# A change to a kernel

A Trainium2 kernel in raw Bass. Each change is traced through the code before it is run; then its result is given, and at the end why.

## The inputs

From the reference program:

~~~python
kernel_name = 'mk_adj_preln_d1_adj_256_1eaeac'
_drawn_inputs = setup_inputs
def setup_inputs(seed: int = 0):
    np.random.seed(seed)
    _w = jnp.asarray
    def _rec_inputs():
        import jax
        import jax.numpy as jnp
        _gk = jax.random.key(seed)
        x = -0.0005207 + 1.001 * jax.random.normal(jax.random.fold_in(_gk, 1), (8, 2048, 256), jnp.float32)
        _w = (1.0 + jnp.arange(2048, dtype=jnp.float32)) ** -0.5
        _w = _w / _w.mean()
        _pij = jnp.clip(0.00390625 * _w[:, None] * _w[None, :], 0.0, 1.0)
        _a = jax.random.uniform(jax.random.fold_in(_gk, 2), (8, 2048, 2048)) < _pij
        adj = _a.astype(jnp.int32)
        return x, adj
    x, adj = _rec_inputs()
    def _L0_gnn_setup():
        import jax, jax.numpy as jnp
        import numpy as np
        B, N, D = (8, 1024, 256)
        H, HO = (4, 64)
        T = 5
        NEG = -1000000000.0
        EPS = 1e-06
        key = jax.random.key(seed)
        ks = jax.random.split(key, 6)
        nodes_embed = jax.random.normal(ks[0], (B, N, D), dtype=jnp.float32)
        node_adj = jax.random.randint(ks[1], (B, N, N), 0, T + 1)
        W = jax.random.normal(ks[2], (H, D, HO), dtype=jnp.float32) * (1.0 / np.sqrt(D))
        a_src = jax.random.normal(ks[3], (H, T, HO), dtype=jnp.float32) * 0.1
        a_dst = jax.random.normal(ks[4], (H, T, HO), dtype=jnp.float32) * 0.1
        bias = jnp.zeros((H, HO), dtype=jnp.float32)
        ln_gamma = jnp.ones((H, HO), dtype=jnp.float32)
        ln_beta = jnp.zeros((H, HO), dtype=jnp.float32)
        return {'nodes_embed': nodes_embed, 'node_adj': node_adj, 'W': W, 'a_src': a_src, 'a_dst': a_dst, 'bias': bias, 'ln_gamma': ln_gamma, 'ln_beta': ln_beta}
    _L0_gnn_all = _L0_gnn_setup()
    _L0_gnn_in = {k: v for k, v in _L0_gnn_all.items() if k in ('W', 'a_src', 'a_dst', 'bias', 'ln_gamma', 'ln_beta', )}
    del _L0_gnn_all
    return {
        "x": x,
        "adj": adj,
        "L0_gnn_W": _L0_gnn_in["W"],
        "L0_gnn_a_src": _L0_gnn_in["a_src"],
        "L0_gnn_a_dst": _L0_gnn_in["a_dst"],
        "L0_gnn_bias": _L0_gnn_in["bias"],
        "L0_gnn_ln_gamma": _L0_gnn_in["ln_gamma"],
        "L0_gnn_ln_beta": _L0_gnn_in["ln_beta"],
    }
def setup_inputs(seed=0):
    import zlib
    import numpy as np
    out = dict(_drawn_inputs(seed))
    spreads = {'L0_gnn_bias': (0.0, 0.1), 'L0_gnn_ln_gamma': (1.0, 0.2), 'L0_gnn_ln_beta': (0.0, 0.1)}
    factors = {}
    for name, (base, spread) in spreads.items():
        noise = np.random.default_rng([zlib.crc32(name.encode()), seed]).standard_normal(out[name].shape)
        drawn = base * np.exp(spread * noise) if base else spread * noise
        out[name] = jnp.asarray(drawn.astype(out[name].dtype))
    for name, factor in factors.items():
        out[name] = (out[name] * factor).astype(out[name].dtype)
    return out
~~~

## The kernel

This version passes the check below. Parts that the changes do not touch are left out, as marked.

~~~python
from contextlib import ExitStack
import concourse.bass as bass
from concourse import mybir
P = 128
HEADS, HEAD_DIM, TYPES = 4, 64, 5
DIM = HEADS * HEAD_DIM
KC = DIM // P
AUG = HEAD_DIM + 1
PROJ = 2 * HEADS * TYPES
SRC, DST = 0, HEADS * TYPES
GCOLS = HEADS * 4 * AUG
UNIT_TILES = 4
UNIT = UNIT_TILES * P
# ... lines 14 to 17 left out
START = 24
def done(n):
    return n + START + 1
def freed(n, depth):
    return n + START + 1 - depth
# ... lines 23 to 29 left out
AX = mybir.AxisListType
def build(nc, x, adj, W, a_src, a_dst, bias, gamma, beta, out):
    batches, nodes, _ = x.shape
    tiles = nodes // P
    all_tiles = batches * tiles
    units = all_tiles // UNIT_TILES
    batch_units = tiles // UNIT_TILES
    groups = tiles // 4
# ... lines 38 to 40 left out
    h_dram = nc.dram_tensor("h_rows", (batches * nodes, DIM), F32).ap()
    uv_dram = nc.dram_tensor("uv_rows", (batches * nodes, GCOLS), F16).ap()
    score_dram = nc.dram_tensor("score_rows", (batches * nodes, PROJ), F32).ap()
    scoreT_dram = nc.dram_tensor("score_cols", (PROJ, batches * nodes), F32).ap()
    hsum_dram = nc.dram_tensor("h_sum", (batches, 2 * HEADS * AUG), F16).ap()
    keep = ExitStack()
    with keep:
        def sb(stack, name, shape, dt):
            return stack.enter_context(nc.sbuf_tensor(name, shape, dt))
        def ps(stack, name, shape, dt):
            return stack.enter_context(nc.psum_tensor(name, shape, dt))
        def sem(stack, name):
            return stack.enter_context(nc.semaphore(name))
# ... lines 54 to 59 left out
        neg_d = sb(keep, "neg_d", [P, batches * HEADS * tiles], F32)
# ... lines 61 to 65 left out
        with ExitStack() as early:
            wx = sb(early, "wx", [P, KC, DIM + PROJ], F32)
            setup_block(nc, sb, ps, sem, W, a_src, a_dst, bias, gamma, beta, wx, ident16, ident32,
                        bias_b, gamma_b, beta_b, eps, extremes, sum_aa)
            rows_block(nc, sb, ps, sem, batches, tiles, groups, x_rows, wx, ident32, rho, neg_d,
                       eps, extremes, h_dram, uv_dram, score_dram, scoreT_dram, hsum_dram)
        edges_block(nc, sb, ps, sem, batches, tiles, units, batch_units, x_rows, adj_rows, out_rows,
# ... lines 73 to 75 left out
        general_block(nc, sb, ps, sem, batches, tiles, all_tiles, x_rows, adj_rows, out_rows, h_dram,
                      score_dram, scoreT_dram, ident32, bias_b, gamma_b, beta_b, eps, verdict)
def setup_block(nc, sb, ps, sem, W, a_src, a_dst, bias, gamma, beta, wx, ident16, ident32,
                bias_b, gamma_b, beta_b, eps, extremes, sum_aa):
    with ExitStack() as s:
        a_t = sb(s, "a_t", [P, HEADS // 2, PROJ], F32)
# ... lines 82 to 88 left out
        with nc.Block() as block:
            @block.sync
            def _(sp):
                for h in range(HEADS):
                    sp.dma_start(wx[:, :, h * HEAD_DIM:(h + 1) * HEAD_DIM],
                                 W[h].rearrange("(k p) e -> p k e", p=P)).then_inc(loaded, 16)
                sp.wait_ge(a_clear, 1)
                for first, a in ((SRC, a_src), (DST, a_dst)):
                    for h in range(HEADS):
                        row, col = (h % 2) * HEAD_DIM, first + h * TYPES
                        with nc.allow_non_contiguous_dma(reason="1280 numbers, once"):
                            sp.dma_start(a_t[row:row + HEAD_DIM, h // 2, col:col + TYPES],
# ... lines 101 to 120 left out
            def _(pe):
# ... lines 122 to 130 left out
                for k in range(KC):
                    for pair in range(HEADS // 2):
                        last = nc.tensor.matmul(v_ps[:, k, 0:PROJ], w_t[:, pair, k, :],
# ... lines 134 to 137 left out
            def _(dve):
                dve.wait_ge(transposed, 1)
                nc.vector.tensor_copy(w_t[:], w_ps[:]).then_inc(w_ready, 1)
                dve.wait_ge(projected, 1)
                nc.vector.tensor_copy(wx[:, :, DIM:DIM + PROJ], v_ps[:, :, 0:PROJ])
def rows_block(nc, sb, ps, sem, batches, tiles, groups, x_rows, wx, ident32, rho, neg_d, eps,
               extremes, h_dram, uv_dram, score_dram, scoreT_dram, hsum_dram):
# ... lines 145 to 152 stand in the diff
        score = [sb(s, f"score{q}", [P, tiles, PROJ], F32) for q in (0, 1)]
        scoreT = [sb(s, f"scoreT{q}", [PROJ, span], F32) for q in (0, 1)]
        stats = sb(s, "stats", [P, tiles, 6], F32)
        mean_var = sb(s, "mean_var", [P, tiles, 2], F32)
        deviation = sb(s, "deviation", [P, tiles], F32)
        rstd = [sb(s, f"rstd{q}", [P, tiles], F32) for q in (0, 1)]
        shift = [sb(s, f"shift{q}", [P, tiles], F32) for q in (0, 1)]
        normed = [sb(s, f"normed{i}", [P, DIM], F32) for i in range(4)]
        normed_t = [sb(s, f"normed_t{i}", [P, KC, 4 * P], F32) for i in (0, 1)]
        u_exp = sb(s, "u_exp", [P, tiles, HEADS], F32)
        v_exp = sb(s, "v_exp", [P, tiles, HEADS], F32)
        whole = [sb(s, f"whole{i}", [P, HEADS, 2 * AUG], F32) for i in range(4)]
# ... lines 165 to 171 stand in the diff
        sum_ps = ps(s, "sum_ps", [P, 512], F32)
        ones_made = sem(s, "ones_made")
        stats_done, mv_done, dev_done = sem(s, "stats_done"), sem(s, "mv_done"), sem(s, "dev_done")
        rstd_done, shift_done = sem(s, "rstd_done"), sem(s, "shift_done")
# ... lines 176 to 184 stand in the diff
        sum_stored, passed = sem(s, "sum_stored"), sem(s, "passed")
        STORES = HEADS + 2
        def lagging(b, q, slot, lag, slots):
            if slot >= lag:
                return None if isinstance(b, int) and b == batches else (b, q, slot - lag)
            return None if isinstance(b, int) and b == 0 else (b - 1, 1 - q, slot - lag + slots)
        def all_batches(engine, slots_of_batch):
            for q in (0, 1):
                slots_of_batch(q, q)
            if steps > 2:
                with engine.Fori(1, steps - 1) as i:
                    for q in (0, 1):
                        slots_of_batch(2 * i + q, q)
            if steps > 1:
                for q in (0, 1):
                    slots_of_batch(batches - 2 + q, q)
            slots_of_batch(batches, 0)
        def is_at(b, last):
            return isinstance(b, int) and b == last
        with nc.Block() as block:
            @block.gpsimd
# ... lines 206 to 212 stand in the diff
                nc.gpsimd.memset(ones[:], 1.0)
# ... lines 214 to 225 stand in the diff
                    rows = x_rows[bass.ds(b * span, span), :].rearrange("(t p) d -> p t d", p=P)
                    sp.dma_start(xt[q][:], rows).then_inc(x_loaded[q], 16)
                def store_uv(b, g):
                    sp.wait_ge(lo_done, done(tiles * b + 4 * g + 3))
                    four = uv_dram[bass.ds(b * span + g * 4 * P, 4 * P), :]
                    sp.dma_start(four.rearrange("(t p) c -> p t c", p=P),
                                 parts[g % 2][:].rearrange("p t h l e -> p t (h l e)")
                                 ).then_inc(uv_stored[g % 2], 16)
                def store_rows(b, q):
                    rows = bass.ds(b * span, span)
                    sp.wait_ge(h_copied, done(tiles * b + tiles - 1))
                    for h in range(HEADS):
                        cols = slice(h * HEAD_DIM, (h + 1) * HEAD_DIM)
                        sp.dma_start(h_dram[rows, cols].rearrange("(t p) e -> p t e", p=P),
                                     haug[q][:, :, h, 0:HEAD_DIM]).then_inc(rows_stored[q], 16)
                    sp.wait_ge(e_copied, done(tiles * b + tiles - 1))
                    sp.dma_start(score_dram[rows, :].rearrange("(t p) c -> p t c", p=P),
                                 score[q][:]).then_inc(rows_stored[q], 16)
                    wait_apart(sp, sT_copied, done(groups * b + groups - 1), passed)
                    sp.dma_start(scoreT_dram[:, rows], scoreT[q][:]).then_inc(rows_stored[q], 16)
                def store_sum(b):
                    sp.wait_ge(sum_copied, done(b))
                    sp.dma_start(hsum_dram[bass.ds(b, 1), :], hsum[:].rearrange("o l c -> o (l c)")
                                 ).then_inc(sum_stored, 16)
                def slots(b, q):
                    if not (is_at(b, batches - 1) or is_at(b, batches)):
                        sp.wait_ge(normed_done, done(tiles * b - 1))
                        load(b + 1, 1 - q)
                    if not is_at(b, 0):
                        store_uv(b - 1, 0)
                        store_rows(b - 1, 1 - q)
                        store_uv(b - 1, 1)
                        store_sum(b - 1)
                        for g in range(2, groups):
                            store_uv(b - 1, g)
                load(0, 0)
                all_batches(sp, slots)
                for q in (0, 1):
                    sp.wait_ge(rows_stored[q], 16 * (START + STORES * steps))
                    sp.wait_ge(uv_stored[q], 16 * (START + batches * groups // 2))
                sp.wait_ge(sum_stored, 16 * (START + batches))
            @block.scalar
            def _(act):
                def take_deviation(b):
                    act.wait_ge(mv_done, done(b))
                    act.wait_ge(rstd_done, freed(b, 1))
                    nc.scalar.activation(deviation[:], mean_var[:, :, 1], ACT.Sqrt,
                                         bias=eps[:, 0:1]).then_inc(dev_done, 1)
                def norm(b, q, t):
                    if t == 0:
                        act.wait_ge(shift_done, done(b))
                    act.wait_ge(transposed, freed(pairs * b + t // 2, 2))
                    nc.scalar.activation(normed[t % 4][:], xt[q][:, t, :], ACT.Relu,
                                         scale=rstd[q][:, t:t + 1], bias=shift[q][:, t:t + 1]
                                         ).then_inc(normed_done, 1)
                def copy_h(b, q, t):
                    if t == 0:
                        act.wait_ge(rows_stored[q], 16 * (b // 2 * STORES + START))
                        act.wait_ge(sum_made, freed(b, 2))
                    act.wait_ge(h_made, done(tiles * b + t))
                    nc.scalar.activation(
# ... lines 287 to 292 stand in the diff
                    for first, scale, to in (
                            (DST, 1.0, u_exp[:, t:t + 4, :]), (DST, 0.01, v_exp[:, t:t + 4, :]),
                            (SRC, 0.99, rho[:, bass.ds(b * tiles + t, 4), :])):
                        last = nc.scalar.activation(
                            to, score[q][:, t:t + 4, first:first + HEADS * TYPES:TYPES], ACT.Exp,
                            scale=scale)
                    last.then_inc(exps_done, 1)
                def split_hi(b, q, t):
                    if t % 4 == 0:
                        act.wait_ge(uv_stored[t // 4 % 2], 16 * (groups // 2 * b + t // 8 + START))
                    act.wait_ge(whole_done, done(tiles * b + t))
                    nc.scalar.activation(parts[t // 4 % 2][:, t % 4, :, 0, :],
                                         whole[t % 4][:], ACT.Copy).then_inc(hi_done, 1)
                def slots(b, q):
                    for t in range(tiles):
                        if not is_at(b, batches):
                            norm(b, q, t)
# ... lines 310 to 315 stand in the diff
                        at_hi = lagging(b, q, t, HI_LAG, tiles)
                        if at_hi:
                            split_hi(*at_hi)
                        if t == tiles - 2 and not (is_at(b, batches - 1) or is_at(b, batches)):
                            take_deviation(b + 1)
                take_deviation(0)
                all_batches(act, slots)
            @block.tensor
            def _(pe):
                def transpose_pair(b, r):
                    pe.wait_ge(normed_done, done(tiles * b + 2 * r + 1))
                    pe.wait_ge(t_copied, freed(pairs * b + r, 2))
# ... lines 328 to 333 left out
                def product(b, t):
                    pe.wait_ge(t_copied, done(pairs * b + t // 2))
                    pe.wait_ge(e_copied, freed(tiles * b + t, 4))
                    for k in range(KC):
                        last = nc.tensor.matmul(
                            h_ps[t % 4][:, 0:DIM + PROJ],
                            normed_t[t // 4 % 2][:, k, t % 4 * P:(t % 4 + 1) * P],
                            wx[:, k, :], start=k == 0, stop=k == KC - 1)
                    last.then_inc(h_made, 1)
                def scores_across(b, g):
                    pe.wait_ge(sT_copied, freed(groups * b + g, 1))
                    for k in range(KC):
                        last = nc.tensor.matmul(sT_ps[0:PROJ, :], wx[:, k, DIM:DIM + PROJ],
# ... lines 347 to 361 stand in the diff
                            transpose_pair(b, r)
                        at_h = lagging(b, q, r, PRODUCT_LAG, pairs)
                        if at_h:
                            for t in (2 * at_h[2], 2 * at_h[2] + 1):
# ... lines 366 to 375 stand in the diff
            def _(dve):
                def take_stats(b, q, t):
                    if t == 0:
                        dve.wait_ge(x_loaded[q], 16 * done(b // 2))
                    for one in range(t, t + 4):
                        last = nc.vector.bn_stats(stats[:, one, :], xt[q][:, one, :])
                    last.then_inc(stats_done, 1)
                def take_mean_var(b, t):
                    wait_apart(dve, stats_done, done(groups * b + t // 4), passed)
                    for one in range(t, t + 4):
                        last = nc.vector.bn_aggr(mean_var[:, one, :], stats[:, one, :])
                    if t == tiles - 4:
                        last.then_inc(mv_done, 1)
                def invert_deviation(b, q):
                    dve.wait_ge(dev_done, done(b))
                    dve.wait_ge(normed_done, freed(tiles * b, tiles + 1))
# ... lines 392 to 397 left out
                def copy_transposed(b, r):
                    g = r // 2
                    dve.wait_ge(transposed, done(pairs * b + r))
                    dve.wait_ge(sT_made, freed(groups * b + g, 2))
                    nc.vector.tensor_copy(normed_t[g % 2][:, :, r % 2 * 2 * P:(r % 2 + 1) * 2 * P],
                                          t_ps[r % 2][:]).then_inc(t_copied, 1)
                def copy_score(b, q, t):
                    if t == 0:
                        dve.wait_ge(rows_stored[q], 16 * (b // 2 * STORES + START))
# ... lines 407 to 416 stand in the diff
                    dve.wait_ge(lo_done, freed(tiles * b + t, 4))
                    for n, factor in ((0, u_exp), (1, v_exp)):
                        last = nc.vector.scalar_tensor_tensor(
                            out=whole[t % 4][:, :, n * AUG:(n + 1) * AUG], in0=haug[q][:, t, :, :],
# ... lines 421 to 446 stand in the diff
                            score[q][:, :, first:first + HEADS * TYPES:TYPES].rearrange("p t h -> p h t"),
# ... lines 448 to 454 stand in the diff
                    inside = not is_at(b, batches)
                    next_too = inside and not is_at(b, batches - 1)
# ... lines 457 to 481 stand in the diff
                            if r >= 3 and r - 3 < groups:
                                take_mean_var(b + 1, 4 * (r - 3))
                            if r == pairs - 1:
                                invert_deviation(b + 1, 1 - q)
                    if next_too:
                        take_shift(b + 1, 1 - q)
                for g in range(groups):
                    take_stats(0, 0, 4 * g)
                for g in range(groups):
# ... lines 491 to 493 left out
                all_batches(dve, slots)
def edges_block(nc, sb, ps, sem, batches, tiles, units, batch_units, x_rows, adj_rows, out_rows,
# ... lines 496 to 504 left out
    with ExitStack() as s:
# ... lines 506 to 510 left out
        uv = sb(s, "uv", [P, 2 * tiles, HEADS, 4 * AUG], F16)
        hsum = sb(s, "hsum_b", [P, 2 * 2 * HEADS * AUG], F16)
# ... lines 513 to 515 left out
        seg = [sb(s, f"seg{i}", [P, UNIT_TILES, 4 * AUG], F32) for i in (0, 1)]
        av = [sb(s, f"av{i}", [P, UNIT_TILES, HEADS, AUG], F32) for i in (0, 1)]
        both = sb(s, "both", [P, UNIT_TILES, 2 * AUG], F32)
        num = sb(s, "num", [P, UNIT_TILES, AUG], F32)
        rden = sb(s, "rden", [P, UNIT_TILES], F32)
        o = sb(s, "o", [P, UNIT_TILES, HEAD_DIM], F32)
        sq = sb(s, "sq", [P, UNIT_TILES, HEAD_DIM], F32)
# ... lines 523 to 545 left out
        def over(t, n=HEAD_DIM):
            return t.unsqueeze(2).to_broadcast([P, UNIT_TILES, n])
        def row_of_head(row, h):
            cols = row[:, h * HEAD_DIM:(h + 1) * HEAD_DIM]
            return cols.unsqueeze(1).to_broadcast([P, UNIT_TILES, HEAD_DIM])
        with nc.Block() as block:
            @block.gpsimd
            def _(pool):
                for one in (cast_done, a_turned, at_done, unit_ready, degree_done, lone_done, av_made,
                            av_copied, step_done, masks_done, m_made, chunk_used, m_copied, folded,
                            av_used, h_used, centred, squared, var_done, dev_done, y_based, y_done):
                    pool.sem_inc(one, START)
                for one in (*edge_loaded, *own_loaded, *s_loaded, *y_stored, uv_loaded):
                    pool.sem_inc(one, 16 * START)
                with pool.Fori(0, units // 2) as i:
                    for q in (0, 1):
                        pool.wait_ge(own_loaded[q], 16 * (2 * i + 2 + START))
                        nc.gpsimd.tensor_tensor(y[q][:], y[q][:],
                                                beta_b[:].unsqueeze(1).to_broadcast([P, UNIT_TILES, DIM]),
                                                ALU.add).then_inc(y_based, 1)
            @block.sync
            def _(sp):
# ... lines 568 to 575 left out
                def load_uv(g):
                    q, part = g // batch_units % 2, g % batch_units
                    rows = uv_dram[bass.ds(g % units * UNIT, UNIT), :]
                    to = uv[:, bass.ds(q * tiles + part * UNIT_TILES, UNIT_TILES), :, :]
                    sp.dma_start(to.rearrange("p t h c -> p t (h c)"),
                                 rows.rearrange("(t p) c -> p t c", p=P)).then_inc(uv_loaded, 16)
                    width = 2 * HEADS * AUG // batch_units
                    row = hsum_dram[bass.ds(g // batch_units % batches, 1), bass.ds(part * width, width)]
# ... lines 584 to 590 left out
                def unit(k, q, first):
                    sp.wait_ge(m_made, done(k // batch_units * tiles * UNIT_TILES - 1))
                    sp.wait_ge(uv_loaded, 16 * (2 * (k + batch_units) + START))
                    load_uv(k + batch_units)
                    sp.wait_ge(h_used, freed(HEADS * k, HEADS + 1))
                    sp.dma_start(h_own[q][:], unit_rows(h_dram, k)).then_inc(own_loaded[q], 16)
                    sp.wait_ge(y_stored[q], 16 * (k // 2 + START))
# ... lines 598 to 618 left out
                with sp.Fori(1, units // 2) as i:
# ... lines 620 to 622 left out
                for q in (0, 1):
                    sp.wait_ge(y_stored[q], 16 * (START + units // 2))
            @block.scalar
            def _(act):
                def cast(m, slot):
                    act.wait_ge(edge_loaded[slot], 16 * done(m // 2))
                    act.wait_ge(a_turned, freed(2 * m + 1, 4))
                    nc.scalar.activation(a_row[slot][:].rearrange("p t c -> p (t c)"), edge[slot][:],
                                         ACT.Copy, accum_out=degree[:, bass.ds(m, 1)]
                                         ).then_inc(cast_done, 1)
                def take_at(m, parity, it, half):
                    if it == 0 and half == 0:
                        act.wait_ge(masks_done, freed(chunks * m, chunks * HEADS + 1))
# ... lines 636 to 641 left out
                def mark_lone(n, slot):
                    act.wait_ge(degree_done, done(n))
                    act.wait_ge(av_made, freed(n, 2))
                    nc.scalar.activation(lone[slot][:], ident16[:], ACT.Relu, bias=neg_degree[slot][:]
                                         ).then_inc(lone_done, 1)
                def take_av(n, parity, it):
                    if it == 0:
                        act.wait_ge(av_used, freed(n, HEADS + 1))
                    act.wait_ge(av_made, done(n))
                    nc.scalar.activation(av[parity][:, it, :, :].rearrange("p h e -> p (h e)"),
                                         av_ps[it % 2][:, 0:HEADS * AUG], ACT.Copy
                                         ).then_inc(av_copied, 1)
                def compare(p, parity, h, c):
# ... lines 655 to 658 left out
                    act.wait_ge(masks_done, freed(chunks * p + c, chunks))
# ... lines 660 to 664 left out
                def take_products(p, h, it):
                    act.wait_ge(m_made, done(UNIT_TILES * p + it))
                    if it == 0:
                        act.wait_ge(folded, freed(p, 2))
                    src = m_ps[it][:, 0:4 * AUG].rearrange("p (l u e) -> p l u e", l=2, u=2)
                    dst = seg[h % 2][:, it, :].rearrange("p (l u e) -> p l u e", l=2, u=2)
                    nc.scalar.activation(dst[:, :, 0, :], src[:, :, 0, :], ACT.Copy,
                                         scale=rho[:, bass.ds(p // HEADS * UNIT_TILES + it, 1), h])
                    nc.scalar.activation(dst[:, :, 1, :], src[:, :, 1, :], ACT.Copy
# ... lines 674 to 677 left out
                def head_deviation(g):
                    act.wait_ge(var_done, done(g))
                    nc.scalar.activation(stat[:, 2, :], stat[:, 1, :], ACT.Sqrt, bias=eps[:, 1:2],
                                         scale=1.0 / HEAD_DIM).then_inc(dev_done, 1)
# ... lines 682 to 715 left out
                if passes > 2 * body:
                    with act.Fori(1, passes // body - 1) as r:
# ... lines 718 to 724 left out
            def _(pe):
                def transpose(m, i, half):
                    if half == 0:
                        pe.wait_ge(cast_done, done(m))
                    pe.wait_ge(at_done, freed(2 * m + half, 2))
# ... lines 730 to 733 left out
                def multiply_a(n, i, q):
                    parity, it = i // UNIT_TILES % 2, i % UNIT_TILES
                    pe.wait_ge(av_copied, freed(n, 2))
                    pe.wait_ge(at_done, done(2 * n + 1))
                    out = av_ps[it % 2][:, 0:HEADS * AUG]
                    for j in range(tiles):
                        for part in (0, 1):
                            v = slice((2 * part + 1) * AUG, (2 * part + 2) * AUG)
# ... lines 742 to 745 left out
                    for part in (0, 1):
                        first = (2 * q + part) * HEADS * AUG
                        last = nc.tensor.matmul(out, lone[it % 2][:], hsum[:, first:first + HEADS * AUG],
                                                start=False, stop=part == 1)
                    last.then_inc(av_made, 1)
                def multiply_m(p, i, it, q):
                    h = i % HEADS
                    pe.wait_ge(m_copied, freed(UNIT_TILES * p + it, UNIT_TILES))
                    for j in range(tiles):
                        if it == 0 and j % 4 == 0:
                            pe.wait_ge(masks_done, done(chunks * p + j // 4))
                        last = nc.tensor.matmul(m_ps[it][:, 0:4 * AUG],
# ... lines 758 to 766 left out
                pe.wait_ge(uv_loaded, 16 * (2 * batch_units + START))
                for n in range(AV_AHEAD):
                    multiply_a(n, n, 0)
                with pe.Fori(0, batches // 2) as r:
                    for i in range(2 * tiles):
# ... lines 772 to 779 left out
                        if (i + AV_AHEAD) % tiles == 0:
                            pe.wait_ge(uv_loaded, 16 * (2 * batch_units * (2 * r + q + 2) + START))
# ... lines 782 to 784 left out
            def _(dve):
# ... lines 786 to 790 left out
                def finish_steps(g, i):
# ... lines 792 to 795 left out
                    def fold_parts():
                        dve.wait_ge(m_copied, done(UNIT_TILES * g + UNIT_TILES - 1))
                        nc.vector.tensor_tensor(both[:], seg[h % 2][:, :, 0:2 * AUG],
                                                seg[h % 2][:, :, 2 * AUG:4 * AUG], ALU.add
                                                ).then_inc(folded, 1)
                    def add_av():
# ... lines 802 to 804 left out
                        nc.vector.tensor_tensor(num[:], both[:, :, 0:AUG], av[parity][:, :, h, :], ALU.add
                                                ).then_inc(av_used, 1)
                    def subtract_mv():
                        dve.wait_ge(av_used, done(g))
                        nc.vector.tensor_tensor(num[:], num[:], both[:, :, AUG:2 * AUG], ALU.subtract
                                                ).then_inc(fin_step, 1)
                    def invert():
                        own(1)
                        nc.vector.reciprocal(rden[:], num[:, :, HEAD_DIM]).then_inc(fin_step, 1)
                    def divide():
                        own(2)
                        nc.vector.tensor_tensor(o[:], num[:, :, 0:HEAD_DIM], over(rden[:]), ALU.mult
                                                ).then_inc(fin_step, 1)
                    def add_bias():
                        own(3)
                        nc.vector.tensor_tensor(o[:], o[:], row_of_head(bias_b, h), ALU.add
                                                ).then_inc(fin_step, 1)
                    def relu_add_h():
                        own(4)
                        if h == 0:
                            dve.wait_ge(own_loaded[parity], 16 * (2 * (g // body) + 2 + START))
                        nc.vector.scalar_tensor_tensor(
                            out=o[:], in0=o[:], scalar=0.0,
                            in1=h_own[parity][:, :, h * HEAD_DIM:(h + 1) * HEAD_DIM],
                            op0=ALU.max, op1=ALU.add).then_inc(h_used, 1)
                    def head_sum():
                        dve.wait_ge(h_used, done(g))
                        nc.vector.tensor_reduce(stat[:, 0, :], o[:], axis=AX.X, op=ALU.add
                                                ).then_inc(fin_step, 1)
                    def centre():
                        own(5)
                        nc.vector.scalar_tensor_tensor(out=o[:], in0=over(stat[:, 0, :]),
                                                       scalar=1.0 / HEAD_DIM, in1=o[:],
                                                       op0=ALU.mult, op1=ALU.subtract).then_inc(centred, 1)
                    def variance():
                        dve.wait_ge(squared, done(g))
                        nc.vector.tensor_reduce(stat[:, 1, :], sq[:], axis=AX.X, op=ALU.add
# ... lines 842 to 854 left out
                    def add_to_y():
                        own(8)
                        cols = y[parity][:, :, h * HEAD_DIM:(h + 1) * HEAD_DIM]
                        if h == 0:
                            dve.wait_ge(y_based, done(g // HEADS))
                        nc.vector.tensor_tensor(cols, cols, o[:], ALU.add).then_inc(y_done, 1)
# ... lines 861 to 863 left out
                def turn(p, i, finish):
# ... lines 865 to 868 left out
                    if h == 0:
                        dve.wait_ge(at_done, done(2 * (UNIT_TILES * k + UNIT_TILES - 1) + 1))
                        nc.vector.tensor_tensor(sum_aa[:], sum_aa[:], squares[parity][:], ALU.add)
# ... lines 872 to 874 left out
                    for c in range(chunks):
                        if c < chunks - 1:
                            dve.wait_ge(chunk_used, freed((chunks - 1) * p + c, 2 * (chunks - 1)))
                        else:
                            dve.wait_ge(m_made, freed(UNIT_TILES * p + UNIT_TILES - 1, 2 * UNIT_TILES))
                        if c in by_act:
# ... lines 881 to 885 left out
                            for one in next(at_step) + next(at_step):
                                one()
# ... lines 888 to 890 left out
                        for j in range(4 * c, 4 * c + 4):
                            last = nc.vector.scalar_tensor_tensor(
# ... lines 893 to 897 left out
                            for one in next(at_step):
                                one()
                def negate_degree(n, slot):
                    dve.wait_ge(cast_done, done(n))
                    dve.wait_ge(lone_done, freed(n, 2))
# ... lines 903 to 910 left out
                with dve.Fori(1, passes // body) as r:
                    for i in range(body):
                        turn(r * body + i, i, True)
                for g in (passes - 2, passes - 1):
                    for steps in finish_steps(g, g % body):
                        for one in steps:
                            one()
def verdict_block(nc, sb, ps, sem, all_tiles, extremes, degree, sum_aa, verdict):
    with ExitStack() as s:
# ... lines 920 to 925 left out
        with nc.Block() as block:
            @block.vector
            def _(dve):
                nc.vector.tensor_reduce(sums[:, 0:1], degree[:, 0:all_tiles], axis=AX.X, op=ALU.add)
                nc.vector.tensor_reduce(sums[:, 1:2], sum_aa[:], axis=AX.X, op=ALU.add).then_inc(summed, 1)
# ... lines 931 to 939 left out
                nc.vector.tensor_reduce(all_good[:], good[:], axis=AX.XY, op=ALU.min).then_inc(step, 1)
# ... lines 941 to 943 left out
            def _(pool):
# ... lines 945 to 948 left out
                nc.gpsimd.partition_all_reduce(total[:], sums[:], P, bass.bass_isa.ReduceOp.add
                                               ).then_inc(reduced, 1)
def general_block(nc, sb, ps, sem, batches, tiles, all_tiles, x_rows, adj_rows, out_rows, h_dram,
                  score_dram, scoreT_dram, ident32, bias_b, gamma_b, beta_b, eps, verdict):
    span = tiles * P
    with ExitStack() as s:
# ... lines 955 to 959 left out
        h_head = sb(s, "g_h_head", [P, tiles, HEAD_DIM], F32)
        source = sb(s, "g_source", [P, PROJ], F32)
# ... lines 962 to 980 left out
        def over_head(t):
            return t.unsqueeze(2).to_broadcast([P, HEADS, HEAD_DIM])
        with nc.Block() as block:
            @block.sync
            def _(sp):
                wrong = sp.value_load(verdict[0:1, 0:1], min_val=0, max_val=1)
                with sp.If(wrong > 0):
                    for one in (head_done, product_done):
                        sp.sem_inc(one, 1)
                    sp.sem_inc(y_stored, 16)
                    with sp.Fori(0, all_tiles) as n:
                        rows = bass.ds(n * P, P)
                        b = n // tiles
                        sp.wait_ge(y_stored, 16 * n + 16)
                        for to, row in ((edge, adj_rows), (source, score_dram), (h_own, h_dram),
                                        (x_own, x_rows)):
                            sp.dma_start(to[:], row[rows, :]).then_inc(own_loaded, 16)
                        for h in range(HEADS):
# ... lines 999 to 1004 left out
                            sp.dma_start(h_head[:],
                                         h_dram[bass.ds(b * span, span), h * HEAD_DIM:(h + 1) * HEAD_DIM]
                                         .rearrange("(t p) e -> p t e", p=P)).then_inc(head_loaded, 16)
                        sp.wait_ge(y_done, n + 1)
                        sp.dma_start(out_rows[rows, :], o[:]).then_inc(y_stored, 16)
# ... lines 1010 to 1012 left out
            def _(act):
                wrong = act.value_load(verdict[0:1, 0:1], min_val=0, max_val=1)
                with act.If(wrong > 0):
                    with act.Fori(0, all_tiles) as n:
                        for h in range(HEADS):
# ... lines 1018 to 1021 left out
                            for quarter in range(tiles // 4):
                                cols = slice(4 * quarter, 4 * quarter + 4)
                                last = nc.scalar.activation(probs_t[:, cols, :], t_ps[:, cols, :], ACT.Copy)
                            last.then_inc(turned_copied, 1)
                        act.wait_ge(var_done, n + 1)
                        nc.scalar.activation(hstat[:, 2, :], hstat[:, 1, :], ACT.Sqrt, bias=eps[:, 1:2],
                                             scale=1.0 / HEAD_DIM).then_inc(dev_done, 1)
                act.nop()
            @block.tensor
            def _(pe):
                wrong = pe.value_load(verdict[0:1, 0:1], min_val=0, max_val=1)
                with pe.If(wrong > 0):
                    with pe.Fori(0, all_tiles) as n:
                        for h in range(HEADS):
# ... lines 1036 to 1043 left out
                            for j in range(tiles):
                                last = nc.tensor.matmul(o_ps[:, 0:HEAD_DIM], probs_t[:, j, :],
# ... lines 1046 to 1050 left out
            def _(dve):
# ... lines 1052 to 1054 left out
                with dve.If(wrong > 0):
                    with dve.Fori(0, all_tiles) as n:
# ... lines 1057 to 1062 left out
                        for h in range(HEADS):
                            dve.wait_ge(head_loaded, 16 * HEAD * (HEADS * n + h + 1))
                            for t in range(TYPES):
# ... lines 1066 to 1069 left out
                                link(nc.vector.scalar_tensor_tensor(
                                    out=to[:] if t == 0 else to, in0=target[:, t, :],
                                    scalar=source[:, col:col + 1], in1=match[:], op0=ALU.add, op1=ALU.mult))
                                if t:
                                    link(nc.vector.tensor_tensor(weight[:], weight[:], target[:, t, :],
                                                                 ALU.add))
# ... lines 1076 to 1078 left out
                            link(nc.vector.scalar_tensor_tensor(out=weight[:], in0=match[:],
                                                                scalar=NO_EDGE, in1=weight[:],
                                                                op0=ALU.mult, op1=ALU.add))
                            nc.vector.tensor_reduce(neg_max[:], weight[:], axis=AX.X, op=ALU.max,
# ... lines 1083 to 1085 left out
                            nc.vector.tensor_scalar(o[:, h * HEAD_DIM:(h + 1) * HEAD_DIM],
                                                    o_ps[:, 0:HEAD_DIM], inv_sum[:], None, ALU.mult
# ... lines 1088 to 1105 left out
                        nc.vector.tensor_tensor(o[:], o[:], x_own[:], ALU.add).then_inc(y_done, 1)
# ... lines 1107 to 1126 left out
~~~

## The check

Each version is built for the chip and then run in the instruction-level simulator with its race detector on. The run must end, and the outputs must be finite and agree with the reference within bounds. A version can fail by a data race, a semaphore race, a deadlock, NaN or inf, wrong values, a read of memory that it has not written, or a refusal by the build. The simulator fills memory that was never written with NaN and refuses most reads of bytes that still belong to an earlier tile. The race detector takes semaphore waits and drains, with what follows from them, as order. Queue order serves between TensorE's matmuls and transposes, except in the row-tile case below; on another engine it does not order a compute instruction's write after an earlier compute instruction's read, whatever the distance. It also counts as data races, when nothing orders them, two engines on one PSUM bank and 32-partition quadrant, reads included; two matmuls from different row tiles of one tiling mode into one bank and quadrant; and two Pool instructions in which different Q7 cores both read or both write the same 16 partitions, the cores being counted from each operand's start partition. A wait on an engine's compute instruction covers its earlier compute instructions. Most reads of SBUF or PSUM bytes last written under another tensor's name are refused, padding included.

## Change 1, to the kernel above

~~~diff
--- before.py
+++ after.py
@@ -145,8 +145,8 @@
     pairs = tiles // 2
     steps = batches // 2
     span = tiles * P
-    COPY_LAG, EXP_LAG, HI_LAG = 4, 9, 12
-    PRODUCT_LAG, SCORE_LAG, ACROSS_LAG, SUM_LAG, UV_LAG = 1, 2, 3, 3, 5
+    COPY_LAG, ACROSS_LAG, EXP_LAG, HI_LAG = 4, 7, 9, 12
+    PRODUCT_LAG, SCORE_LAG, SUM_LAG, UV_LAG = 1, 2, 3, 5
     with ExitStack() as s:
         xt = [sb(s, f"xt{q}", [P, tiles, DIM], F32) for q in (0, 1)]
         haug = [sb(s, f"haug{q}", [P, tiles, HEADS, AUG], F32) for q in (0, 1)]
@@ -165,7 +165,9 @@
         parts = [sb(s, f"parts{i}", [P, 4, HEADS, 2, 2 * AUG], F16) for i in (0, 1)]
         ones = sb(s, "ones", [P, 1], F32)
         hsum = sb(s, "hsum", [1, 2, HEADS * AUG], F16)
+        tile_sum = [sb(s, f"tile_sum{q}", [P, HEADS * AUG], F32) for q in (0, 1)]
         batch_max = sb(s, "batch_max", [P, 3, HEADS], F32)
+        pair_max = sb(s, "pair_max", [P, pairs, HEADS], F32)
         t_ps = [ps(s, f"t_ps{i}", [P, KC, 2 * P], F32) for i in (0, 1)]
         h_ps = [ps(s, f"h_ps{i}", [P, 512], F32) for i in range(4)]
         sT_ps = ps(s, "sT_ps", [P, 4 * P], F32)
@@ -176,9 +178,11 @@
         normed_done, transposed = sem(s, "normed_done"), sem(s, "transposed")
         t_copied, h_made, h_copied = sem(s, "t_copied"), sem(s, "h_made"), sem(s, "h_copied")
         e_copied, sT_made, sT_copied = sem(s, "e_copied"), sem(s, "sT_made"), sem(s, "sT_copied")
-        sum_made, sum_copied = sem(s, "sum_made"), sem(s, "sum_copied")
+        tiles_added, sum_made, sum_copied = (sem(s, "tiles_added"), sem(s, "sum_made"),
+                                             sem(s, "sum_copied"))
         exps_done, whole_done = sem(s, "exps_done"), sem(s, "whole_done")
         hi_done, lo_done, max_done = sem(s, "hi_done"), sem(s, "lo_done"), sem(s, "max_done")
+        pair_max_done = sem(s, "pair_max_done")
         x_loaded = [sem(s, f"x_loaded{q}") for q in (0, 1)]
         rows_stored = [sem(s, f"rows_stored{q}") for q in (0, 1)]
         uv_stored = [sem(s, f"uv_stored{i}") for i in (0, 1)]
@@ -206,7 +210,8 @@
             def _(pool):
                 for one in (stats_done, mv_done, dev_done, rstd_done, shift_done, normed_done,
                             transposed, t_copied, h_made, h_copied, e_copied, sT_made, sT_copied,
-                            sum_made, sum_copied, exps_done, whole_done, hi_done, lo_done, max_done):
+                            tiles_added, sum_made, sum_copied, exps_done, whole_done, hi_done, lo_done, max_done,
+                            pair_max_done):
                     pool.sem_inc(one, START)
                 for one in (*x_loaded, *rows_stored, *uv_stored, sum_stored):
                     pool.sem_inc(one, 16 * START)
@@ -214,12 +219,31 @@
                 for q in (0, 1):
                     last = nc.gpsimd.memset(haug[q][:, :, :, HEAD_DIM:AUG], 1.0)
                 last.then_inc(ones_made, 1)
-                with pool.Fori(0, batches) as b:
+                def split_lo(b, q, t):
+                    pool.wait_ge(hi_done, done(tiles * b + t))
+                    nc.gpsimd.tensor_tensor(parts[t // 4 % 2][:, t % 4, :, 1, :], whole[t % 4][:],
+                                            parts[t // 4 % 2][:, t % 4, :, 0, :],
+                                            ALU.subtract).then_inc(lo_done, 1)
+                def add_tile(b, q, t):
+                    rows = haug[q][:].rearrange("p t h e -> p t (h e)")
+                    pool.wait_ge(h_copied, done(tiles * b + t))
+                    if t == 0:
+                        return
+                    if t == 1:
+                        pool.wait_ge(sum_made, freed(b, 2))
+                    else:
+                        pool.wait_ge(tiles_added, done((tiles - 1) * b + t - 2))
+                    nc.gpsimd.tensor_tensor(tile_sum[q][:], rows[:, 0, :] if t == 1 else tile_sum[q][:],
+                                            rows[:, t, :], ALU.add).then_inc(tiles_added, 1)
+                def slots(b, q):
                     for t in range(tiles):
-                        pool.wait_ge(hi_done, done(tiles * b + t))
-                        nc.gpsimd.tensor_tensor(parts[t // 4 % 2][:, t % 4, :, 1, :], whole[t % 4][:],
-                                                parts[t // 4 % 2][:, t % 4, :, 0, :],
-                                                ALU.subtract).then_inc(lo_done, 1)
+                        at_sum = lagging(b, q, t, COPY_LAG, tiles)
+                        if at_sum:
+                            add_tile(*at_sum)
+                        at_lo = lagging(b, q, t, HI_LAG, tiles)
+                        if at_lo:
+                            split_lo(*at_lo)
+                all_batches(pool, slots)
             @block.sync
             def _(sp):
                 def load(b, q):
@@ -287,6 +311,12 @@
                         haug[q][:, t, :, 0:HEAD_DIM],
                         h_ps[t % 4][:, 0:DIM].rearrange("p (h e) -> p h e", h=HEADS),
                         ACT.Copy).then_inc(h_copied, 1)
+                def copy_across(b, q, g):
+                    if g == 0:
+                        act.wait_ge(rows_stored[q], 16 * (b // 2 * STORES + START))
+                    act.wait_ge(sT_made, done(groups * b + g))
+                    nc.scalar.activation(scoreT[q][:, g * 4 * P:(g + 1) * 4 * P], sT_ps[0:PROJ, :],
+                                         ACT.Copy).then_inc(sT_copied, 1)
                 def exponentials(b, q, t):
                     act.wait_ge(e_copied, done(tiles * b + t + 3))
                     act.wait_ge(whole_done, freed(tiles * b + t + 3, tiles))
@@ -310,6 +340,9 @@
                         at_h = lagging(b, q, t, COPY_LAG, tiles)
                         if at_h:
                             copy_h(*at_h)
+                        at_across = lagging(b, q, t, ACROSS_LAG, tiles)
+                        if at_across and at_across[2] % 4 == 0:
+                            copy_across(at_across[0], at_across[1], at_across[2] // 4)
                         at_exp = lagging(b, q, t, EXP_LAG, tiles)
                         if at_exp and at_exp[2] % 4 == 0:
                             exponentials(*at_exp)
@@ -347,15 +380,11 @@
                                                 normed_t[g % 2][:, k, :], start=k == 0,
                                                 stop=k == KC - 1)
                     last.then_inc(sT_made, 1)
-                def add_to_sum(b, q, t):
-                    pe.wait_ge(h_copied, done(tiles * b + t))
-                    if t == 0:
-                        pe.wait_ge(sum_copied, freed(b, 1))
-                    one = nc.tensor.matmul(sum_ps[0:1, 0:HEADS * AUG], ones[:],
-                                           haug[q][:, t, :, :].rearrange("p h e -> p (h e)"),
-                                           start=t == 0, stop=t == tiles - 1)
-                    if t == tiles - 1:
-                        one.then_inc(sum_made, 1)
+                def add_rows(b, q):
+                    pe.wait_ge(tiles_added, done((tiles - 1) * b + tiles - 2))
+                    pe.wait_ge(sum_copied, freed(b, 1))
+                    nc.tensor.matmul(sum_ps[0:1, 0:HEADS * AUG], ones[:], tile_sum[q][:], start=True,
+                                     stop=True).then_inc(sum_made, 1)
                 def slots(b, q):
                     for r in range(pairs):
                         if not is_at(b, batches):
@@ -366,10 +395,8 @@
                                 product(at_h[0], t)
                             if at_h[2] % 2 == 1:
                                 scores_across(at_h[0], at_h[2] // 2)
-                        at_sum = lagging(b, q, r, SUM_LAG, pairs)
-                        if at_sum:
-                            for t in (2 * at_sum[2], 2 * at_sum[2] + 1):
-                                add_to_sum(at_sum[0], at_sum[1], t)
+                        if r == SUM_LAG and not is_at(b, 0):
+                            add_rows(b - 1, 1 - q)
                 pe.wait_ge(ones_made, 1)
                 all_batches(pe, slots)
             @block.vector
@@ -407,10 +434,6 @@
                     dve.wait_ge(h_copied, done(tiles * b + t))
                     nc.vector.tensor_copy(score[q][:, t, :], h_ps[t % 4][:, DIM:DIM + PROJ]
                                           ).then_inc(e_copied, 1)
-                def copy_across(b, q, g):
-                    dve.wait_ge(sT_made, done(groups * b + g))
-                    nc.vector.tensor_copy(scoreT[q][:, g * 4 * P:(g + 1) * 4 * P], sT_ps[0:PROJ, :]
-                                          ).then_inc(sT_copied, 1)
                 def make_uv(b, q, t):
                     if t % 4 == 0:
                         dve.wait_ge(exps_done, done(groups * b + t // 4))
@@ -421,26 +444,33 @@
                             scalar=SCALE, in1=factor[:, t, :].unsqueeze(2).to_broadcast([P, HEADS, AUG]),
                             op0=ALU.mult, op1=ALU.mult)
                     last.then_inc(whole_done, 1)
+                def take_pair_max(b, q, r):
+                    dve.wait_ge(h_copied, done(tiles * b + 2 * r + 1))
+                    if r == 0:
+                        dve.wait_ge(max_done, done(3 * b - 3))
+                    nc.vector.tensor_reduce(
+                        pair_max[:, r, :],
+                        haug[q][:, 2 * r:2 * r + 2, :, 0:HEAD_DIM].rearrange("p t h e -> p h t e"),
+                        axis=AX.XY, op=ALU.max, apply_absolute_value=True).then_inc(pair_max_done, 1)
                 def take_sum(b):
                     dve.wait_ge(sum_made, done(b))
                     dve.wait_ge(sum_stored, 16 * (b + START))
                     nc.vector.tensor_copy(hsum[:, 0, :], sum_ps[0:1, 0:HEADS * AUG]).then_inc(max_done, 1)
                 def take_sum_lo(b):
-                    dve.wait_ge(max_done, done(3 * b))
+                    dve.wait_ge(max_done, done(3 * b + 1))
                     nc.vector.tensor_tensor(hsum[:, 1, :], sum_ps[0:1, 0:HEADS * AUG], hsum[:, 0, :],
                                             ALU.subtract).then_inc(sum_copied, 1)
                 def take_batch_max(b, q):
                     dve.wait_ge(e_copied, done(tiles * b + tiles - 1))
                     dve.wait_ge(max_done, done(3 * b - 1))
-                    dve.wait_ge(h_copied, done(tiles * b + tiles - 1))
+                    dve.wait_ge(pair_max_done, done(pairs * b + pairs - 1))
                     nc.vector.tensor_scalar(
                         neg_d[:, bass.ds(b * (HEADS * tiles), HEADS * tiles)].rearrange(
                             "p (h t) -> p h t", h=HEADS),
                         score[q][:, :, DST:DST + HEADS * TYPES:TYPES].rearrange("p t h -> p h t"),
                         -1.0, None, ALU.mult)
                     nc.vector.tensor_reduce(
-                        batch_max[:, 0, :], haug[q][:, :, :, 0:HEAD_DIM].rearrange("p t h e -> p h t e"),
-                        axis=AX.XY, op=ALU.max, apply_absolute_value=True)
+                        batch_max[:, 0, :], pair_max[:].rearrange("p r h -> p h r"), axis=AX.X, op=ALU.max)
                     for n, first in ((1, DST), (2, SRC)):
                         last = nc.vector.tensor_reduce(
                             batch_max[:, n, :],
@@ -448,7 +478,7 @@
                             axis=AX.X, op=ALU.max, apply_absolute_value=True)
                     last.then_inc(max_done, 1)
                 def take_extremes(b):
-                    dve.wait_ge(max_done, done(3 * b + 1))
+                    dve.wait_ge(max_done, done(3 * b))
                     nc.vector.tensor_tensor(extremes[:], extremes[:], batch_max[:], ALU.max
                                             ).then_inc(max_done, 1)
                 def slots(b, q):
@@ -457,25 +487,24 @@
                     for r in range(pairs):
                         if inside:
                             copy_transposed(b, r)
+                        if r == SUM_LAG + 1 and not is_at(b, 0):
+                            take_sum(b - 1)
                         at_score = lagging(b, q, r, SCORE_LAG, pairs)
                         if at_score:
                             for t in (2 * at_score[2], 2 * at_score[2] + 1):
                                 copy_score(at_score[0], at_score[1], t)
-                        at_across = lagging(b, q, r, ACROSS_LAG, pairs)
-                        if at_across and at_across[2] % 2 == 0:
-                            copy_across(at_across[0], at_across[1], at_across[2] // 2)
-                        if r == SUM_LAG - 1 and not is_at(b, 0):
-                            take_sum(b - 1)
+                        if r == SUM_LAG and not is_at(b, 0):
+                            take_batch_max(b - 1, 1 - q)
+                        at_max = lagging(b, q, r, SUM_LAG, pairs)
+                        if at_max:
+                            take_pair_max(*at_max)
                         at_uv = lagging(b, q, r, UV_LAG, pairs)
                         if at_uv:
                             for t in (2 * at_uv[2], 2 * at_uv[2] + 1):
                                 make_uv(at_uv[0], at_uv[1], t)
-                        if r == SUM_LAG - 1 and not is_at(b, 0):
-                            take_sum_lo(b - 1)
-                        if r == SUM_LAG and not is_at(b, 0):
-                            take_batch_max(b - 1, 1 - q)
                         if r == SUM_LAG + 1 and not is_at(b, 0):
                             take_extremes(b - 1)
+                            take_sum_lo(b - 1)
                         if next_too:
                             if r >= 2 and r - 2 < groups:
                                 take_stats(b + 1, 1 - q, 4 * (r - 2))
~~~

### Trace

1. Hunks in order.
 - Lags: ACROSS_LAG goes from 3 pairs to 7 tiles, as ACT uses it.
 - New SBUF: `tile_sum` (2 x 260 fp32 = 2080 B) and `pair_max` (8 x 4 fp32 = 128 B), about 2.2 KiB per partition.
 - New semaphores `tiles_added` and `pair_max_done`, both in the START list.
 - Pool: a Fori of `split_lo` becomes `slots` with `add_tile` at lag 4 and `split_lo` at lag 12.
 - ACT: gains `copy_across`, with a new wait on `rows_stored`.
 - PE: 16 ones-matmuls become one `add_rows` on `tile_sum`.
 - DVE: loses `copy_across`, gains `take_pair_max`; `take_sum`, `take_batch_max`, `take_extremes` and `take_sum_lo` are reordered, with new `max_done` numbers.

 Sizes: batches 8, tiles 16, pairs 8, groups 4, steps 4.

2. Counting convention. `done(n)` is n+25, met after n+1 increments; `freed(n,d)` is met after n+1-d.
 `max_done` rises three times per batch. New DVE order in the slots of batch b+1: r=3 `take_batch_max` (3b+1 increments in all), then r=4 `take_sum` (3b+2), then `take_extremes` (3b+3), then `take_sum_lo`.
 - `take_batch_max(b)` waits done(3b-1), 3b increments: previous extremes. Agrees.
 - `take_extremes` waits done(3b), 3b+1 increments: batch max. Agrees; reads `batch_max`.
 - `take_sum_lo` waits done(3b+1), 3b+2 increments: `take_sum`. Agrees, and reads `hsum[:,0]` after it.

 All increments come from DVE in queue order.

3. `pair_max`. `take_pair_max(b,r)` runs at slot r+3: r=0..4 in slots 3..7 of b, r=5..7 in slots 0..2 of b+1. `take_batch_max(b)` at slot 3 of b+1 precedes `take_pair_max(b+1,0)` in the same slot. It waits done(8b+7): all eight pairs. Met.
 Overwrite of `pair_max[0]` by b+1: it waits `max_done` done(3(b+1)-3)=done(3b), 3b+1 increments, which is `take_batch_max(b)`'s last reduce. That wait covers the earlier reduce that read `pair_max`. Rows 1..7 follow in the queue behind the same wait. For b=0 it is done(-3)=22, below START.
 At the last call b=8, `lagging` gives None for slot>=3, and slots 0..2 give (7, 1, 5..7). Good.
 The 4-D input view `p h t e` has h, t, e reduced over XY into [P,4]: legal shape, maxima of absolute values. The second reduce takes X over r; the values are already nonnegative. Right.

4. `haug[q]` lifetime. Readers: PE formerly, now Pool `add_tile`; DVE `make_uv` and `take_pair_max`; SP stores. Writer: `copy_h(b+2)`, t=0, waits `rows_stored[q]` for b's stores and `sum_made` freed(b+2,2), b+1 increments: `add_rows(b)`. `add_rows` waits `tiles_added` done(15b+14), every add of b, so Pool's reads end first.
 DVE's `take_pair_max(b)` reads: what orders `copy_h(b+2)` after them? `copy_h(b+2,0)` runs after `norm(b+2,4)`, which waits `shift_done` done(b+2), taken by DVE at the end of slots(b+1), after `take_pair_max(b,7)` at slot 2 of b+1. The semaphore's line is left out, but `take_shift` is called there; a wait on a DVE instruction covers earlier ones. `make_uv(b)` with lag 5 ends at slot 4 of b+1, also earlier.

5. `tile_sum`. t=0 returns after a wait; t=1 writes row0+row1; t=2..15 accumulate: 15 increments per batch. t=2 waits done(15b+0), the t=1 add; t=15 waits done(15b+13). Agrees. t=1's wait `sum_made` freed(b,2), b-1 increments, is `add_rows(b-2)` done reading `tile_sum[q]`. Good.
 First add reads `rows[:,0,:]`: the `h_copied` waits for t=0 and t=1 cover the head columns. The ones columns are Pool's own memset across all partitions: each core writes and reads its own 16 partitions. Is that write visible without a wait? `last.then_inc(ones_made, 1)` is waited by PE before any matmul; `h_copied` follows from `h_made`, so from `ones_made`, and both memsets are covered. Closed.
 Operands: fp32 SBUF, [P,260] each, no PSUM, as the Trainium skill's GPSIMD page requires.

6. Pool's two-instruction rule: different cores reading or writing the same partitions arises only when start partitions differ; all here start at 0.
 `split_lo` at slot 12: b's t=0..3 in slots 12..15, t=4..15 in slots 0..11 of b+1. ACT's HI_LAG is also 12, so orders match. Its waits are unchanged. `parts` rewriting is guarded by `uv_stored`, and `whole` by `lo_done` freed 4.

7. `scoreT` moved to ACT. PE's `scores_across(b,g)` runs when at_h is odd, r=2g+2, and waits `sT_copied` freed(4b+g,1), the previous copy. ACT `copy_across(g)` at tile slot 4g+7: g=0,1,2 at 7, 11, 15; g=3 at slot 3 of b+1. Overwrite guard: `rows_stored[q]` 16*(6(b//2)+24), b-2's six stores, the `scoreT` store included. For symbolic b=2i+q, b//2 is folded the same way in `copy_h`. Good.
 The store waits `sT_copied` done(4b+3). Bank: `sT_ps` has a PE writer and ACT reader, ordered both ways. `scoreT` is [40, 2048]; the source `sT_ps[0:PROJ]` is one bank of 512. Legal.
 DVE's `normed_t` guard is `sT_made`, untouched.

8. Removed DVE `copy_across` waits: did they order anything else? DVE's former `sT_made` wait covered PE's products; `copy_transposed` waits `sT_made` freed(4b+g,2) itself. `score` is guarded in `copy_score` by `rows_stored`, plus `exps_done` through later waits: `copy_score(b+2)` follows `make_uv(b)`'s wait `exps_done` done(4b+3). Fine.
 `wait_apart(sp, sT_copied, ...)` has its definition left out; its use of `passed` keeps.

9. PSUM `sum_ps`: `add_rows(b)` waits `sum_copied` freed(b,1), b increments: `take_sum_lo(b-1)`. DVE reads after `sum_made`. The matmul has start and stop True, output [1,260], K=128, all fp32. Good.
 `hsum`: `take_sum(b)` rewrites after `sum_stored` 16*(b+24), b stores. Those stores waited `take_sum_lo`. Good.

10. Deadlock trace at the boundary, slots of b+1 (call B). PE at r=3 in B: transpose 3, product 2 (tiles 4,5), then `add_rows(b)`, needing all Pool adds of b. Pool adds t=12..15 at slots 0..3 of B, interleaved with `split_lo(b,4..7)`. Those need ACT `split_hi(b,4..7)`, needing `whole_done` for tiles 4..7 of b, made by DVE `make_uv` at pair r=7 (pairs 2: tiles 4,5) and B r=0 (pair 3: tiles 6,7).
 Pool slot 3 in order: add 15 comes before `split_lo` 7, so adds need only lo 4..6, hence `make_uv(b)` pair 3 at DVE B r=0. DVE at B r=0 waits only `copy_transposed(B,0)`, `copy_score` of b pair 6 and `take_pair_max` pair 5. No wait on `add_rows`.
 `copy_h(b,15)` sits at ACT slot 3 of B, after `norm(B,3)`; ACT slots 0..2 hold `split_hi(b,4..6)`. PE product b tiles 14,15 at B r=0 wait `t_copied` and `e_copied` freed 4 (tile 11, DVE B... pair 5, DVE slot 7 of b). Fine.

11. DVE B r=1: `copy_score` of b pair 7 needs `h_copied` 15, ACT slot 3. ACT slots 0..3 need `split_hi(b,6)`, `make_uv` at DVE B r=0, before it. `norm(B,3)` needs `transposed` freed(pairs*B+1,2): previous pair 7. But `copy_across(b,3)` at ACT slot 3 and `copy_h(b,15)` precede `split_hi(b,7)`; `copy_across(b,3)` needs PE `scores_across(b,3)`, B r=0 after products 14,15, needing `sT_copied` of g=2, ACT slot 15 of b. Fine.
 Exponentials, EXP_LAG 9, run at ACT slots 9, 13, and 1, 5 of B: group 2 at slot 1 needs `e_copied(b,11)`, DVE slot 7 of b; group 3 at slot 5 needs `e_copied(b,15)`, DVE B r=1. It also needs `whole_done` freed by 16. Meets.
 DVE B r=1 `make_uv` pair 4 needs group 2 exponentials, ACT slot 1, and `lo_done` freed(8,4): tile 4, Pool B slot 0. Good. DVE r=2 `make_uv` tiles 10,11 need lo 6,7, at Pool slots 2 and 3.

12. Does PE stalling at `add_rows` (r=3) block what Pool needs? `add 15` needs ACT slot 3, which needs PE through r=0 and DVE through r=0; `norm(B,0)` needs shift from slot end of b. PE r=1, r=2 need `normed` up to 2r+1: r=3 needs tiles 6,7, so ACT slot 7.
 ACT slots 4..7: `copy_h(B,0)` at 4 needs `sum_made` freed(B,2) = `add_rows(b-1)`, earlier. `copy_h(B,3)` at slot 7 needs product tile 3, PE r=2. `copy_across(B,0)` at slot 7 needs `scores_across(B,0)`, PE r=2 (at_h 1). `split_hi(b,11)` at slot 11 or `split_hi(b,8..10)` at 4..6 need `uv_stored` for the slot and DVE r=1,2. `norm(B,7)` leads its slot, so PE r=3 needs only ACT slot 6. PE r=2 product tiles 2,3 need `t_copied(1)`; r=3 product 4,5 need `e_copied(B,0..1)`: freed(4,4) is tile 0, DVE r=2, needing `h_copied(B,1)`, ACT slot 5. ACT slot 4 `split_hi(b,8)` needs make_uv pair 4, DVE r=1; slot 5 pair 4 too. Fine; slot 6 `split_hi(b,10)` needs DVE r=2 `make_uv`, after `copy_score(B,0..1)` with `h_copied(B,1)` at slot 5. Fine.
 DVE r=2 `take_pair_max(b,7)`: `h_copied` 15. Fine.

13. DVE r=4: `take_sum(b)` sits before `copy_score(B,4..5)`, needing `add_rows(b)` at PE r=3 and `sum_stored` of b-1. PE r=3 needs nothing from DVE r=4. SP: for slots(B): load waits `normed_done`; `store_uv(b,0)`, `store_rows(b)`, `store_uv(b,1)` then `store_sum(b)`; the previous pass's `store_sum(b-1)` and `store_uv(b-1,3)` need only lo of b-1. `load(B+1)` waits done(16B-1), b's norms.
 `split_hi(b,8)`, ACT slot 4, needs `uv_stored` of group 0 of b, 16*(2b+1+24): `store_uv(b,0)`, needing lo 3 and SP past `store_uv(b-1,3)` with lo 15 of b-1, Pool slot 11 of b. Good.
 `split_hi(b,12)`, ACT slot 8, needs `store_uv(b,1)`, which SP issues after `store_rows(b)`: `h_copied` 15 (slot 3), `e_copied` 15 (DVE r=1), `sT_copied(b,3)`, ACT slot 3. All before slot 8. This passes because 7+12=19 wraps to slot 3, ahead of slot 8.
 `uv_stored` lo 7 at Pool slot 3: needs hi 7. Good.

14. DVE r=4 blocking on `add_rows`: `take_sum` needs PE r=3, which needed `e_copied` tiles up to B,1. Met. PE r=4 products 6,7 need tile 3, DVE r=3, `h_copied(B,3)` at ACT 7. ACT 7 `split_hi(b,11)` comes after `copy_h`. DVE r=3 `take_pair_max(B,0)` needs `h_copied(B,1)`. Good. The tail call b=8 has every lagged item falling at slots below lag, so Pool ends at lo 15 and PE runs `add_rows(7,1)`.

15. `q` in the tail: slots(8,0) uses 1-q=1 for batch 7. Right. `add_tile` uses lagged q. Numerics: the sum is now in fp32 adds instead of PE accumulation; small rounding change. The fp32 matmul stays.
 `tile_sum[q]` read and written in place by Pool, with elementwise same-index overlap, behind the previous add's wait. `ones` was set before.
 Space: the total cannot be formed from the printed lines; growth is 2.2 KiB.

16. Weighing. The waits, counts and orders close. The riskiest new access is Pool reading `haug[q]` while `copy_h(b+2)` may overwrite it, closed by `act.wait_ge(sum_made, freed(b, 2))` through `add_rows`' wait on `tiles_added`. Residual risk lies in the unseen space total and left-out DVE lines. The forecast is that the version passes.

Verdict before the run: it passes the check (chance of passing: 83 in 100).

### Result

The version passed the check.

## Why change 1 passed

A near version deadlocked:

~~~text
DeadlockException: Deadlock detected!
simulate(): machine quiescent with 10 timeline(s) still parked — deadlock:
  Core 0: DVE waits for an instruction of its own.
  The program has branches, so an instruction said to be still to come may never run.
  Core 0: DVE is stuck at I-3359 (TensorReduce, kernel.py:451): max_done (Sem129) is 24 and must be >= 27. DVE I-3373 (TensorReduce, kernel.py:475) would add 1, but comes 10 instructions after this wait, on the same engine; 17 more instructions would add to it.
[cut]
~~~

From that version to this one:

~~~diff
--- before.py
+++ after.py
@@ -448,5 +448,5 @@
                     dve.wait_ge(h_copied, done(tiles * b + 2 * r + 1))
                     if r == 0:
-                        dve.wait_ge(max_done, done(3 * b - 1))
+                        dve.wait_ge(max_done, done(3 * b - 3))
                     nc.vector.tensor_reduce(
                         pair_max[:, r, :],
@@ -494,4 +494,6 @@
                             for t in (2 * at_score[2], 2 * at_score[2] + 1):
                                 copy_score(at_score[0], at_score[1], t)
+                        if r == SUM_LAG and not is_at(b, 0):
+                            take_batch_max(b - 1, 1 - q)
                         at_max = lagging(b, q, r, SUM_LAG, pairs)
                         if at_max:
@@ -501,6 +503,4 @@
                             for t in (2 * at_uv[2], 2 * at_uv[2] + 1):
                                 make_uv(at_uv[0], at_uv[1], t)
-                        if r == SUM_LAG and not is_at(b, 0):
-                            take_batch_max(b - 1, 1 - q)
                         if r == SUM_LAG + 1 and not is_at(b, 0):
                             take_extremes(b - 1)
~~~

The easiest place to break is the reuse of `pair_max`. `take_pair_max(b, 0)` writes row 0 again in pair slot 3 of batch b. There the previous batch's `take_batch_max` must first have read all eight rows.

Two lines hold it. `slots` issues `take_batch_max(b - 1, 1 - q)` at `r == SUM_LAG`, ahead of `take_pair_max(*at_max)`. The latter then waits `dve.wait_ge(max_done, done(3 * b - 3))`. For b = 1 that is 25: one increment past `START`, exactly the one `take_batch_max(0)` makes. The wait is needed because, by the check's rule, DVE queue order does not order a write after an earlier read.

The near version had both wrong. It waited `done(3 * b - 1)`, 27 for b = 1, before `take_batch_max(0)` was issued. The message shows that: DVE at a TensorReduce, `max_done` 24, needs 27, and I-3373, which would add 1, comes 10 instructions later on the same engine. Either edit alone should still hang (not run). With only the move, 27 also needs `take_sum(0)` and `take_extremes(0)`, issued at r = 4. With only the new number, the first increment still lies behind the wait. Batch 0 could not show it: `done(-1)` is 24, already met.

On a chip. No chip run of this version is shown, and a pass in the simulator leaves that open.

The trace in hindsight. The forecast was right. Step 3 decided it: it places `take_batch_max(b)` before `take_pair_max(b+1,0)` and counts `done(3b)` as 3b+1 increments; step 2's order of the three `max_done` increments supports it.

Three details are false. Step 4: "`norm(b+2,4)`, which waits `shift_done`"; only t = 0 waits, so it is `norm(b+2,0)`, earlier in the queue, and the conclusion stands. Step 12: "`split_hi(b,11)` at slot 11"; 11 + 12 − 16 is slot 7, as step 14 uses. Step 13: "the previous pass's `store_sum(b-1)` and `store_uv(b-1,3)` need only lo of b-1"; `store_sum(b-1)` waits `sum_copied`, that is `take_sum_lo(b-1)` at DVE r=4 of b, which is still a slot pass earlier, so the conclusion stands. Step 10's list of the DVE waits at B r=0 also leaves out `make_uv`'s own `lo_done` waits, for lo 2 and 3 of b, which Pool makes in slots 14 and 15 of b.

Step 4 rested on the left-out body of `take_shift`, and step 7 on `wait_apart`. The pass settles the open space doubt and shows that no race or deadlock was met in this run.

To carry over. When a new wait on a semaphore is put into an engine's own queue, and that engine makes all its increments, count for the second batch how many increments are issued before the wait; the first batch may be covered by the starting value. Check the threshold and the issue position together.
